# A change to a kernel

A Trainium2 kernel in raw Bass. Each change is traced through the code before it is run; then its result is given, and at the end why.

## The inputs

From the reference program:

~~~python
kernel_name = 'mk_seq_postln_d1_jaxref_r8_0e5d3e'
~~~

The reference program's inputs, by name, type and shape:

~~~text
L0_attn_x: float32 [4, 512, 128]
L0_attn_wq: float32 [128, 128]
L0_attn_wk: float32 [128, 128]
L0_attn_wv: float32 [128, 128]
L0_attn_wgq: float32 [128, 64]
L0_attn_wgk: float32 [128, 64]
L0_attn_wgv: float32 [128, 64]
L0_attn_r_out_w: float32 [64, 128]
L0_attn_gate_local_w: float32 [16, 8]
L0_attn_gate_remote_w: float32 [16, 8]
L0_attn_w_out: float32 [128, 128]
L0_ffn_W1: float32 [8, 128, 512]
L0_ffn_b1: float32 [8, 512]
L0_ffn_W2: float32 [8, 512, 128]
L0_ffn_b2: float32 [8, 128]
~~~

## The kernel

This version passes the check below. Parts that the changes do not touch are left out, as marked.

~~~python
from contextlib import ExitStack
import concourse.bass as bass
from concourse import mybir
ALU = mybir.AluOpType
ACT = mybir.ActivationFunctionType
AX = mybir.AxisListType
F32 = mybir.dt.float32
BF16 = mybir.dt.bfloat16
I32 = mybir.dt.int32
U32 = mybir.dt.uint32
P = 128
NEG = -1.0e30
# ... lines 13 to 15 left out
):
# ... lines 17 to 27 left out
    FC = F // P
    KT_ = S // P
    T = NB * KT_
# ... lines 31 to 54 left out
    with ExitStack() as ctx:
# ... lines 56 to 70 left out
        ident = sb("ident", [P, P])
# ... lines 72 to 93 left out
        Pr = sb("Pr", [P, 2, 3, 512])
# ... lines 95 to 100 left out
        rem = sb("rem", [P, 2, P])
# ... lines 102 to 104 left out
        attT = sb("attT", [P, P])
        y = sb("y", [P, 2, D])
        st = sb("st", [P, 2, 6])
        mv = sb("mv", [P, 2, 2])
        rstd = sb("rstd", [P, 2, 1])
        x1 = sb("x1", [P, T, XW])
        before = sb("before", [P, P], BF16)
        ones = sb("ones", [P, P], BF16)
        eint = sb("eint", [P, 3 * E], I32)
        efl = sb("efl", [P, 3 * E])
        tsum = sb("tsum", [P, KT_])
        near = sb("near", [P, KT_])
        off = sb("off", [P, KT_])
        over = sb("over", [P, KT_])
        frac = sb("frac", [P, KT_])
        onehot = sb("onehot", [P, KT_, E], BF16)
        ranks = sb("ranks", [P, KT_ + 1, E])
        nextrow = sb("nextrow", [P, E])
        cand = sb("cand", [P, KT_, E])
        posf = sb("posf", [P, KT_])
        pos = sb("pos", [P, T], U32)
        padrows = sb("padrows", [P, XW])
        Z = E
        tiles = sb("tiles", [1, 4, Z + E + 1])
        tail_table = sb("tail_table", [1, E], I32)
        full = sb("full", [1, 3, Z + E + 1])
        taken = sb("taken", [1, E])
        tile_scale = sb("tile_scale", [1, 2, E])
        jrow = sb("jrow", [1, 3, ENTRIES])
        jint = sb("jint", [1, 3, ENTRIES], I32)
        reached = sb("reached", [1, ENTRIES, E])
        begun = sb("begun", [1, ENTRIES, E])
        cover = sb("cover", [1, ENTRIES, E])
        gone = sb("gone", [1, FULL])
        base = sb("base", [1, 2, E])
        found1 = sb("found1", [1, 2, FULL])
        found = sb("found", [1, ENTRIES, 4])
        bounds = sb("bounds", [1, 2])
        table1 = sb("table1", [1, 2, FULL], I32)
        table = sb("table", [1, ENTRIES, 4], I32)
        bound_table = sb("bound_table", [1, 2], I32)
        w1_s = sb("w1_s", [P, E + 1, F])
        w2_s = sb("w2_s", [P, E + 1, FC, D])
        b1c = sb("b1c", [P, (E + 1) * FC])
        b2r = sb("b2r", [P, E, D])
        b2s = sb("b2s", [P, E, D])
        xrow = sb("xrow", [P, SLOTS * XW])
        b2q = sb("b2q", [E, D])
        share = sb("share", [E, AHEAD + RESTS])
        pair = sb("pair", [E, E])
        rest_row = sb("rest_row", [1, 2, E])
        fsum = sb("fsum", [P, FULL, D])
        w1f = sb("w1f", [P, WR, 2, F])
        w1a, w1b, w2a, w2b = (sb(n, [P, F]) for n in ("w1a", "w1b", "w2a", "w2b"))
        xs = sb("xs", [P, D])
        xsT = sb("xsT", [P, P])
        ha = sb("ha", [P, FC, P])
        hb = sb("hb", [P, FC, P])
        hc = sb("hc", [P, FC, P])
        xb = sb("xb", [P, D])
        ysum = sb("ysum", [P, D])
        y2 = sb("y2", [P, FULL, D])
        st2 = sb("st2", [P, 6])
        mv2 = sb("mv2", [P, FULL, 2])
        rstd2 = sb("rstd2", [P, FULL])
        yo = sb("yo", [P, FULL, D])
        idx = sb("idx", [P, 1], U32)
        xt = sb("xt", [P, TT, XW])
        xTt = sb("xTt", [P, AHEAD + RESTS])
        ysT = sb("ysT", [P, AHEAD + RESTS])
        y2t = sb("y2t", [P, TT, D])
        st2t = sb("st2t", [P, TT, 6])
        mv2t = sb("mv2t", [P, TT, 2])
        rstd2t = sb("rstd2t", [P, TT])
        yot = sb("yot", [P, TT, D])
        bS = [ctx.enter_context(nc.psum_tensor(f"bS{j}", [P, 1024], F32)) for j in range(2)]
        own = [bS[j][:].rearrange("p (z c) -> p z c", c=256)[:, 0:4:3, :] for j in range(2)]
        bT = bank("bT")
        bV = bank("bV")
        bJ = bank("bJ")
# ... lines 185 to 190 stand in the diff
        slot_hidden = [(ha, bA), (hb, bB), (hc, bX)]
        x_in = [sem(f"x_in{b}") for b in range(NB)]
        xT_in = [sem(f"xT_in{b}") for b in range(NB)]
        first_w_in, mid_w_in, late_w_in = (sem(n) for n in ("first_w_in", "mid_w_in", "late_w_in"))
        ident_ok = sem("ident_ok")
        spare_ok = sem("spare_ok")
        heads_ok = sem("heads_ok")
        masks_ok = sem("masks_ok")
        vconst_ok = sem("vconst_ok")
        pj_ready = sem("pj_ready")
        pj_free = sem("pj_free")
        kx_done = sem("kx_done")
        gk_done = sem("gk_done")
        gv_done = sem("gv_done")
        xp_done = sem("xp_done")
        gates_ok = sem("gates_ok")
        scores, maxed, shifted, exped = ([sem(f"{n}_{j}") for j in ("a", "b", "l")]
                                         for n in ("scores", "maxed", "shifted", "exped"))
        minus_ok = sem("minus_ok")
        rows_ok = sem("rows_ok")
        neg64_ok = sem("neg64_ok")
        latent_ok = sem("latent_ok")
        turned = sem("turned")
        turned_out = sem("turned_out")
        pv_done = sem("pv_done")
        normed = sem("normed")
        remT_up = sem("remT_up")
        remT_out = sem("remT_out")
        rem_up = sem("rem_up")
        gated = sem("gated")
        attT_up = sem("attT_up")
        attT_out = sem("attT_out")
        proj_up = sem("proj_up")
        summed = sem("summed")
        stats = sem("stats")
        ln_done = sem("ln_done")
        dve_step = sem("dve_step")
        pool_step = sem("pool_step")
        stored = sem("stored")
        marked = sem("marked")
        placed = sem("placed")
        scattered = sem("scattered")
        scattered_late = sem("scattered_late")
        w1f_in = [sem(f"w1f_in{j}") for j in range(WR)]
        full_ok = sem("full_ok")
        jrow_ok = sem("jrow_ok")
        ranked = sem("ranked")
        share_ok = sem("share_ok")
        b2q_in = sem("b2q_in")
        first_in = [sem(f"first_in{j}") for j in range(4)]
        half_down = sem("half_down")
        up_a_half = sem("up_a_half")
        up_b_half = sem("up_b_half")
        w2a_ok = sem("w2a_ok")
        w2b_ok = sem("w2b_ok")
        xb_ok = sem("xb_ok")
        w1a_ok = sem("w1a_ok")
        w1b_ok = sem("w1b_ok")
        tail_in = [sem(f"tail_in{t}") for t in range(TT)]
        tail_up = sem("tail_up")
        tail_out = sem("tail_out")
        slot_up = sem("slot_up")
        slot_relu = sem("slot_relu")
        slot_down = sem("slot_down")
        tail_flat = sem("tail_flat")
        tail_back = sem("tail_back")
        tail_y = sem("tail_y")
        tail_bn1 = sem("tail_bn1")
        tail_bn2 = sem("tail_bn2")
        tail_eps = sem("tail_eps")
        tail_rs = sem("tail_rs")
        tail_yo = sem("tail_yo")
        tail_stored = sem("tail_stored")
        pad_ok = sem("pad_ok")
        rest_ok = sem("rest_ok")
        padded = sem("padded")
        tails_ok = sem("tails_ok")
        table_ok = sem("table_ok")
        f_in = sem("f_in")
        b_in = sem("b_in")
# ... lines 271 to 311 left out
        pj = {}
        for use in (first_uses + early_uses + [("V", 0)] + others(0)
                    + [u for t in range(1, T + 3) for u in [("R", NB - 2)] * (t == T - 1) + [("V", t)] * (t < T) + others(t)]):
            pj[use] = len(pj)
        early_bank = {("WG", 0): bS[0][:, 512:1024], ("K", 0): bT, ("Q", 0): bS[1][:, 0:512], ("GQ", 0): bV, ("G", 0): bL}
# ... lines 317 to 355 left out
        def expand(eng, dst, src, mask, n):
            return eng.tensor_tensor(
                dst, src.unsqueeze(1).to_broadcast([src.shape[0], n, src.shape[1]]),
                mask.unsqueeze(2).to_broadcast([src.shape[0], n, src.shape[1]]), ALU.mult)
        @block.sync
        def _(sp):
# ... lines 362 to 376 left out
            for t in range(T):
# ... lines 378 to 380 left out
                if t % KT_ == KT_ - 1 and t // KT_ + 2 < NB:
                    sp.wait_ge(pj_ready, pj[("V", t)] + 1)
# ... lines 383 to 416 left out
            def first_w1(s, to):
                sp.dma_start(to[:].unsqueeze(1),
                             W1[bass.ds((e + s) % E, 1)].rearrange("e p f -> p e f")).then_inc(first_in[s], 16)
            def first_w2(s, to):
                sp.dma_start(to[:].rearrange("p (c d) -> p c d", c=FC),
# ... lines 422 to 443 left out
        def _(pool):
# ... lines 445 to 452 left out
            link(nc.gpsimd.memset(ident[:], 0.0))
            nc.gpsimd.affine_select(out=ident[:], in_=ident[:], compare_op=ALU.not_equal, fill=1.0, base=0,
# ... lines 455 to 520 left out
            def expand_k(t):
                b, k = divmod(t, KT_)
                if k == 0:
                    pool.wait_ge(pj_free, pj[("K", b)] + 1)
                expand(nc.gpsimd, Kx[:, b % 2, :, W + k * P:W + (k + 1) * P], KT[:, b % 2, k * P:(k + 1) * P],
                       slot4[:], 4).then_inc(kx_done, 1)
            def expand_gk(b):
                pool.wait_ge(pj_free, pj[("G", b)] + 1)
# ... lines 529 to 631 left out
            def tail_store(t):
                n = rest_rows(t)
                pool.wait_ge(tail_in[t], 16 * len(REST_TILES[t]))
                pool.wait_ge(tail_yo, t + 1)
                nc.gpsimd.indirect_dma_start(
                    rows_out, bass.IndirectOffsetOnAxis(ap=xt[0:n, t, D:XW].bitcast(U32), axis=0), yot[0:n, t, :], None,
                    bounds_check=T * P - 1, oob_is_err=False).then_inc(tail_stored, 16)
            pool.wait_ge(tail_bn2, 1)
            pool.wait_ge(out_in, last * 16)
            tail_deviation(0)
            tail_store(0)
            for t in range(1, TT):
                tail_deviation(t)
                tail_store(t)
            pool.wait_ge(table_ok, 1)
            pool.wait_ge(out_in, last * 16)
            pool.wait_ge(tail_stored, 16 * TT)
        @block.scalar
        def _(act):
            act.dma_start(first_w[:], first_in_w).then_inc(first_w_in, 16)
            def take(use):
                kind, n = use
                act.wait_ge(pj_ready, pj[use] + 1)
                q = n % 2
                src = early_bank.get(use, bJ)
                if kind == "K":
                    i = nc.scalar.copy(KT[:, q, :], src[:])
                elif kind == "WG":
                    i = nc.scalar.copy(wvg[:, :, 2 * W:VG], src[:, 0:2 * H].unsqueeze(1).to_broadcast([P, 2, 2 * H]))
                elif kind == "Q":
                    i = nc.scalar.copy(QT[:, q, :], src[:])
                elif kind == "GQ":
                    nc.scalar.copy(GQT[0:LD, q, 0:S // 2], src[0:LD, 0:S // 2])
                    i = nc.scalar.copy(GQT[0:LD, q, S // 2:], src[LD:, 0:S // 2])
                elif kind == "R":
                    if n >= 1:
                        act.wait_ge(placed, n)
                    m = (len(chunks[n]) + 1) * E
                    i = nc.scalar.copy(ranks[:].rearrange("p k e -> p (k e)")[:, 0:m], bJ[:, 0:m])
                elif kind == "V":
                    if n < 2:
                        act.wait_ge(vconst_ok, n + 1)
                    else:
                        act.wait_ge(pv_done, 3 * (n - 1))
                    for c in range(2):
                        h = slice(64 * c, 64 * c + 64)
                        e = 2 * W + (1 - c) * 2 * H
                        at = (1 - c) * VG
                        nc.scalar.copy(Vx[h, q, :, :, c * HD:(c + 1) * HD],
                                       bJ[h, at:at + BLK * e].rearrange("p (n e) -> p n e", e=e)[:, :, 0:2 * W].rearrange(
                                           "p n (a d) -> p n a d", d=HD))
                    if n >= 2:
                        act.wait_ge(gates_ok, n - 1)
                    i = nc.scalar.activation(gex[:, q, :], bJ[:, GO:GO + 2 * H], ACT.Exp, scale=-1.0)
                else:
                    if n >= 1:
                        act.wait_ge(gk_done, 2 * n)
                        act.wait_ge(gv_done, n)
                    nc.scalar.mul(GKs[0:LD, q, :], src[0:LD, 0:NL], 1.0 / CH)
                    i = nc.scalar.copy(GVr[:], src[:, NL:NL + KT_ * LD])
                i.then_inc(pj_free, 1)
            def exp(t, j):
                k = t % KT_
                act.wait_ge(shifted[j], t + 1)
                if j == 0:
                    act.wait_ge(shifted[2], t + 1)
                if j == 2:
                    act.wait_ge(shifted[0], t + 1)
                if t >= 2:
                    act.wait_ge(turned, 3 * (t - 2) + j + 1)
                if j < 2:
                    nc.scalar.activation(Pr[:, t % 2, j, :].rearrange("p (z c) -> p z c", z=2), own[j], ACT.Exp,
                                         scale=SCALE).then_inc(exped[j], 1)
                else:
                    n = (k + 1) * P
                    nc.scalar.activation(Pr[:, t % 2, 2, 0:n], bS[0][:, 256:256 + n], ACT.Exp,
                                         scale=SCALE).then_inc(exped[2], 1)
            def turned_copy(t, j):
                u = 3 * t + j
                act.wait_ge(turned, u + 1)
# ... lines 712 to 719 stand in the diff
            def latent_masks(q):
                nc.scalar.copy(GQT[LD:, q, :].rearrange("p (n c) -> p n c", c=CH),
                               ident[LD:, LD:].unsqueeze(2).to_broadcast([LD, NL, CH])).then_inc(latent_ok, 1)
                nc.scalar.copy(
                    GKx[LD:, q, :, :, :],
                    neg64[LD:, :].rearrange("p (m l) -> p m l", l=LB).unsqueeze(2).to_broadcast(
                        [LD, KT_, LH, LB])).then_inc(latent_ok, 1)
            latent_masks(0)
            for use in first_uses + early_uses:
                take(use)
            def relus(dst, src, k, sem_up, bias_of, n, begin=0):
                act.wait_ge(sem_up, k + 1)
                for c in range(begin, n):
                    nc.scalar.activation(dst[:, c, :], src[:, c * P:(c + 1) * P], ACT.Relu,
                                         bias=bias_of(c)).then_inc(relu, 1)
            def columns_copy(k):
# ... lines 736 to 747 stand in the diff
                    take(("V", t))
                if 2 <= t < T + 2:
                    act.wait_ge(remT_up, t - 1)
                    nc.scalar.copy(remT[:], rT).then_inc(remT_out, 1)
                if t == T + 1:
                    for s in (w1a_ok, w1b_ok, w2a_ok, w2b_ok):
                        act.sem_inc(s, FULL + 1)
                    act.sem_inc(half_down, FULL)
# ... lines 756 to 762 stand in the diff
                for use in behind_latent(t):
                    take(use)
                if t < T:
                    exp(t, 2)
                    exp(t, 1)
                for use in behind_remote(t) + behind_weighing(t):
                    take(use)
                if t == 1:
                    latent_masks(1)
            columns_copy(0)
            act.wait_ge(b_in, 16)
            def bias_of(e):
                return lambda c: b1c[:, bass.ds(e * FC + c, 1)]
            def bias_at(e):
                return lambda c: b1c[:, e * FC + c:e * FC + c + 1]
            relus(ha, bA, 0, up_a, bias_of(experts[0]), FC)
            for j in range(FULL):
                if j + 1 < FULL:
                    columns_copy(j + 1)
                    relus(hb, bB, j, up_b, bias_of(experts[j] + 1), FC)
                    relus(ha, bA, j + 1, up_a, bias_of(experts[j + 1]), FC)
                    act.wait_ge(down, j + 1)
                    nc.scalar.copy(fsum[:, j, :], bY[:, 0:D]).then_inc(f_out, 1)
            relus(hb, bB, HEAD, up_b, bias_of(experts[HEAD] + 1), FC // 2)
            columns_copy(FULL)
            relus(hb, bB, HEAD, up_b, bias_of(experts[HEAD] + 1), FC, FC // 2)
            act.wait_ge(down, FULL)
            nc.scalar.copy(fsum[:, HEAD, :], bY[:, 0:D]).then_inc(f_out, 1)
            w1v = w1_s[:].rearrange("p e f -> p (e f)")
            w2v = w2_s[:].rearrange("p e c d -> p (e c d)")
            act.wait_ge(f_in, 32 * (E + 1))
            last1 = load_last1(act)
            kept_expert = first_expert(act, "act_expert")
            def hidden(e, k):
                for c in range(FC):
                    if c % 2 == 0:
                        act.wait_ge(up_a if c else up_a_half, k + 1)
                        act.wait_ge(full_ok, 1)
                    src = bA2 if c >= FC // 2 else bA
                    nc.scalar.activation(ha[:, c, :], src[:, c * P:(c + 1) * P], ACT.Relu,
                                         bias=bias_of(e)(c)).then_inc(relu, 1)
            with act.Fori(FULL, last1) as k:
                hidden(act.snap(kept_expert, min_val=0, max_val=E - 1), k)
                after = load_next(act, k)
                act.reg_mov(kept_expert, after)
                nc.scalar.copy(w1a[:], w1v[:, bass.ds(after * F, F)]).then_inc(w1a_ok, 1)
                act.wait_ge(up_b, k + 1)
                act.wait_ge(full_ok, 1)
                nc.scalar.copy(w1b[:], w1v[:, bass.ds(after * F + F, F)]).then_inc(w1b_ok, 1)
                act.wait_ge(half_down, k + 1)
                act.wait_ge(full_ok, 1)
                nc.scalar.copy(w2a[:], w2v[:, bass.ds(after * F, F)]).then_inc(w2a_ok, 1)
                act.wait_ge(down, k + 1)
                act.wait_ge(full_ok, 1)
                nc.scalar.copy(w2b[:], w2v[:, bass.ds(after * F + F, F)]).then_inc(w2b_ok, 1)
            hidden(act.snap(kept_expert, min_val=0, max_val=E - 1), last1)
            for t in range(TT):
                n = rest_rows(t)
                act.wait_ge(tail_up, t + 1)
                if t == TT - 1:
                    nc.scalar.copy(xTt[:, 0:AHEAD], slot_turn[t][:, n - AHEAD:n])
                nc.scalar.copy(xTt[:, rest_columns(t)], slot_turn[t][:, 0:n]).then_inc(tail_out, 1)
            for i, e in enumerate(ORDER):
                h, src = slot_hidden[i % 3]
                act.wait_ge(slot_up, i + 1)
                if i >= 3:
                    act.wait_ge(slot_down, i - 2)
                n = pass_columns(e)[1]
                for c in range(FC):
                    nc.scalar.activation(h[:, c, 0:n], src[:, c * n:(c + 1) * n], ACT.Relu,
                                         bias=bias_at(e)(c)).then_inc(slot_relu, 1)
        @block.vector
        def _(dve):
            count = [0]
            def link(ins):
                count[0] += 1
                ins.then_inc(dve_step, 1)
                dve.wait_ge(dve_step, count[0])
            nc.vector.memset(spare[:], 1.0).then_inc(spare_ok, 1)
            nc.vector.memset(xT[:, :, 0:W], 0.0)
# ... lines 843 to 850 left out
            for g in range(BLK):
                nc.vector.tensor_copy(
                    ident4[g * W:(g + 1) * W, :, :],
                    ident[g * W:(g + 1) * W, g * W:(g + 1) * W].unsqueeze(1).to_broadcast([W, BLK, W])).then_inc(rows_ok, 1)
# ... lines 855 to 857 left out
            def pooled(b):
                dve.wait_ge(xT_in[b], 16)
                if b >= 2:
                    dve.wait_ge(pj_ready, pj[("G", b - 2)] + 1)
# ... lines 862 to 866 left out
            def gates(t):
                dve.wait_ge(pj_free, pj[("V", t)] + 1)
# ... lines 869 to 886 left out
            def normalise(t):
# ... lines 888 to 898 left out
                nc.vector.tensor_tensor(
                    rem[:, q, 0:LD].rearrange("p (a c d) -> p a c d", c=2, d=HD),
                    pv[:, HP:, 0:2 * HD].rearrange("p a (c d) -> p a c d", c=2),
                    rs[:, q, HP:, :].unsqueeze(3).to_broadcast([P, LP, 2, HD]), ALU.mult).then_inc(normed, 1)
# ... lines 903 to 911 left out
            def residual(t):
# ... lines 913 to 918 left out
                ins.then_inc(summed, 1)
                dve.wait_ge(summed, t + 1)
# ... lines 921 to 949 left out
            def place(c):
                m = KT_
                dve.wait_ge(marked, c + 1)
                if c < NB - 1:
                    dve.wait_ge(pj_free, pj[("R", c)] + 1)
                    r = ranks[:]
                else:
                    dve.wait_ge(ranked, 1)
                    r = bJ[:, 0:(m + 1) * E].rearrange("p (k e) -> p k e", e=E)
# ... lines 959 to 964 left out
            def running(rows):
                src, dst, d = rows[0], rows[1], 1
                while d <= E:
                    link(nc.vector.tensor_tensor(dst[:, Z:], src[:, Z:], src[:, Z - d:Z + E + 1 - d], ALU.add))
                    src, dst, d = dst, (rows[2] if dst is rows[1] else rows[1]), 2 * d
                return src
# ... lines 971 to 1028 left out
            dve.wait_ge(pj_free, pj[("K", 0)] + 1)
# ... lines 1030 to 1033 left out
            nc.vector.memset(rem[:, :, LD:], 0.0)
# ... lines 1035 to 1090 left out
            def column_copy(k):
                dve.wait_ge(xT_up, k + 1)
                dve.wait_ge(up_b, k)
                nc.vector.tensor_copy(xsT[:], bX[:, 0:P]).then_inc(xT_out, 1)
# ... lines 1095 to 1114 left out
            def loop_tile(k, last, wait_store):
                e = dve.snap(kept_expert, min_val=0, max_val=E - 1)
                dve.wait_ge(down, k)
                for c in range(FC):
                    if c % 2 == 0:
                        dve.wait_ge(up_b if c else up_b_half, k + 1)
                    src = bB2 if c >= FC // 2 else bB
                    nc.vector.tensor_scalar(hb[:, c, :], src[:, c * P:(c + 1) * P],
# ... lines 1123 to 1169 left out
        def _(pe):
# ... lines 1171 to 1173 left out
            def fill(use):
                kind, n = use
                if use not in early_bank and use != ("V", 0) and pj[use] >= 1:
                    pe.wait_ge(pj_free, pj[use])
                q = n % 2
                dst = early_bank.get(use, bJ)
                if kind == "WG":
                    pe.wait_ge(mid_w_in, 16)
                    last = mm(dst[:, 0:2 * H], wqT, gmat, start=True, stop=True)
                elif kind == "K":
# ... lines 1184 to 1186 left out
                    last = mm(dst[:], wk_s, xT[:, q, W:], start=True, stop=True)
                elif kind == "Q":
                    last = mm(dst[:], wq_s, xT[:, q, W:], start=True, stop=True)
                elif kind == "GQ":
                    for i in range(2):
                        last = mm(dst[i * LD:(i + 1) * LD, 0:S // 2], wgq_s,
                                  xT[:, q, W + i * S // 2:W + (i + 1) * S // 2], start=True, stop=True)
                elif kind == "R":
# ... lines 1195 to 1197 left out
                    mm(bJ[:, 0:m * E], before[:], oh[:, 0:m * E], start=True, stop=False, skip_group_check=True)
                    for i in range(1, m + 1):
                        last = mm(bJ[:, i * E:(m + 1) * E], ones[:], oh[:, 0:(m + 1 - i) * E], start=False,
                                  stop=(i == m), skip_group_check=True)
                elif kind == "G":
                    pe.wait_ge(xp_done, n + 1)
                    for i in range(LD // W):
                        mm(dst[i * W:(i + 1) * W, 0:NL], wgk_s[:, i * W:(i + 1) * W], xp[:, q, :, 0, :], start=True, stop=True)
                    for m in range(KT_):
                        for i in range(BLK):
                            last = mm(dst[i * W:(i + 1) * W, NL + m * LD:NL + (m + 1) * LD],
                                      xp[:, q, m, :, :].rearrange("p h l -> p (h l)"), wgv_s,
                                      start=True, stop=True)
                else:
                    b, k = divmod(n, KT_)
                    for i in range(BLK):
                        o = k * P + i * W
                        for c in range(2):
                            at = (1 - c) * VG + i * (2 * W + (1 - c) * 2 * H)
                            wide = VG if i == 2 * c + 1 else 2 * W
                            last = mm(bJ[c * 2 * W:(c + 1) * 2 * W, at:at + wide], xT[:, b % 2, o:o + 2 * W],
                                      wvg[:, c, 0:wide], start=True, stop=True)
                last.then_inc(pj_ready, 1)
            def score_rows(t):
                b, k = divmod(t, KT_)
                q = b % 2
                if t == 0:
                    pe.wait_ge(rows_ok, 2 * BLK - 1)
                    pe.wait_ge(masks_ok, 1)
                if k == 0:
                    pe.wait_ge(pj_free, pj[("Q", b)] + 1)
                if t <= 1:
                    pe.wait_ge(kx_done, t + 1)
                elif t >= KT_:
                    pe.wait_ge(kx_done, t - 1)
                if t >= 1:
                    pe.wait_ge(exped[1], t)
                for i in range(BLK):
                    o = k * P + i * W
                    for g in range(BLK):
                        j, z = divmod(g, 2)
                        opens = j == 1 or (z == 1 and k < 2)
                        mm(bS[j][i * W:(i + 1) * W, z * 768:z * 768 + 256],
                           QT[g * W:(g + 1) * W, q, o:o + W], Kx[g * W:(g + 1) * W, q, :, o:o + 2 * W],
                           start=opens, stop=False, skip_group_check=True)
                if k == 0:
                    for g in range(BLK):
                        j, z = divmod(g, 2)
                        rows = slice(g * W, (g + 1) * W)
                        ahead = bS[j][0:W, z * 768:z * 768 + 256].rearrange("p (h c) -> p h c", h=4)[:, :, 0:W]
                        mm(ahead, ident4[rows, 0, :], neg4[rows, 1, 0:W].unsqueeze(1).to_broadcast([W, 4, W]),
                           start=False, stop=False, skip_group_check=True)
                for g in range(BLK):
                    j, z = divmod(g, 2)
                    rows = slice(g * W, (g + 1) * W)
                    last = mm(bS[j][:, z * 768:z * 768 + 256], ident4[rows, :, :].rearrange("p r w -> p (r w)"),
                              neg4[rows, 0, :].unsqueeze(1).to_broadcast([W, 4, 2 * W]),
                              start=False, stop=False, skip_group_check=True)
                    if z == 1:
                        last.then_inc(scores[j], 1)
            def score_latent(t):
                b, k = divmod(t, KT_)
                if k < 2:
                    pe.wait_ge(gk_done, 2 * b + k + 1)
                if k == 0:
                    if b < 2:
                        pe.wait_ge(latent_ok, 2 * b + 2)
                if t >= 1:
                    pe.wait_ge(exped[0], t)
                    pe.wait_ge(exped[2], t)
                for m in range(0, k + 1, 2):
                    n = min(2, k + 1 - m)
                    last = mm(bS[0][:, 256 + m * P:256 + (m + n) * P], GQT[:, b % 2, k * P:(k + 1) * P],
                              GKx[:, b % 2, m:m + n, :, :].rearrange("p m h l -> p (m h l)"),
                              start=True, stop=False, skip_group_check=True)
                last.then_inc(scores[2], 1)
            def take_off(t, j):
                if t == 0 and j == 2:
                    pe.wait_ge(minus_ok, 1)
                pe.wait_ge(maxed[j], t + 1)
                if j != 1:
                    pe.wait_ge(maxed[2 - j], t + 1)
                if j < 2:
                    for z in range(2):
                        last = mm(bS[j][:, z * 768:z * 768 + 256], minus[:],
                                  mx[:, j, 4 * z:4 * z + 4].unsqueeze(2).to_broadcast([P, 4, 2 * W]),
                                  start=False, stop=True, skip_group_check=True)
                else:
                    k = t % KT_
                    for m in range(0, k + 1, 2):
                        n = min(2, k + 1 - m)
                        last = mm(bS[0][:, 256 + m * P:256 + (m + n) * P], minus[:],
                                  mx[:, j, :].unsqueeze(1).unsqueeze(3).to_broadcast([P, n, LH, LB]),
                                  start=False, stop=True, skip_group_check=True)
                last.then_inc(shifted[j], 1)
# ... lines 1293 to 1302 stand in the diff
                pe.wait_ge(turned_out, u + 1)
                if j == 0:
                    pe.wait_ge(pj_free, pj[("V", t)] + 1)
                    if t >= 1:
                        pe.wait_ge(normed, t)
                if j < 2:
                    for c in range(4):
                        a = 4 * j + c
                        for i in range(BLK):
                            last = mm(bV[i * W:(i + 1) * W, a * PW:(a + 1) * PW], PTs[:, j, c, i * W:(i + 1) * W],
                                      Vx[:, q, i, a, :], start=True, stop=True)
                else:
                    b, k = divmod(t, KT_)
                    if k == 0:
                        pe.wait_ge(gv_done, b + 1)
                    for c in range(k + 1):
                        for i in range(BLK):
                            rows = slice(i * W, (i + 1) * W)
                            last = mm(bV[rows, HP * PW:(HP + LP) * PW], PTs[:, j, c, rows],
# ... lines 1322 to 1328 stand in the diff
                n = NB - 1
                pe.wait_ge(marked, n + 1)
                pe.wait_ge(placed, n)
                oh = onehot[:].rearrange("p k e -> p (k e)")
                mm(bJ[:, 0:KT_ * E], before[:], oh, start=True, stop=False, skip_group_check=True)
                for i in range(1, KT_ + 1):
                    last = mm(bJ[:, i * E:(KT_ + 1) * E], ones[:], oh[:, 0:(KT_ + 1 - i) * E], start=False,
                              stop=(i == KT_), skip_group_check=True)
                last.then_inc(ranked, 1)
            def columns(k):
                if isinstance(k, int) and k < FULL:
                    pe.wait_ge(full_in[k], 16)
                    if k >= 1:
                        pe.wait_ge(xT_out, k)
                    nc.tensor.transpose(bX[:, 0:P], xrow[:, k * XW:k * XW + D], ident[:]).then_inc(xT_up, 1)
                else:
                    pe.wait_ge(tile_in, k * 16 + 16)
                    pe.wait_ge(xT_out, k)
                    nc.tensor.transpose(bX[:, 0:P], xs[:], ident[:]).then_inc(xT_up, 1)
            def up(bank_of, k, w, done, half=None):
                pe.wait_ge(xT_out, k + 1)
                for c in range(FC):
                    if c == FC // 2 and half is not None:
                        last.then_inc(half, 1)
                    last = mm(bank_of(c)[:, c * P:(c + 1) * P], w[:, c * P:(c + 1) * P], xsT[:], start=True, stop=True)
                last.then_inc(done, 1)
            w2f = w2_s[:].rearrange("p e c d -> p (e c d)")
            def up_full(j, s):
                if s == 0:
                    pe.wait_ge(w1f_in[j % WR], 32 * (j // WR + 1))
                up(lambda c: bB if s else bA, j, w1f[:, j % WR, s, :], up_b if s else up_a)
            def down_full(j, s):
                if s == 0 and j >= 1:
                    pe.wait_ge(f_out, j)
                h = hb if s else ha
                for c in range(FC):
                    pe.wait_ge(relu, (2 * j + s) * FC + c + 1)
                    last = mm(bY[:, 0:D], h[:, c, :], w2f[:, bass.ds((experts[j] + s) * F + c * P, P)],
                              start=(s == 0 and c == 0), stop=(s == 1 and c == FC - 1))
                if s:
                    last.then_inc(down, 1)
            pe.wait_ge(spare_ok, 1)
            for _ in range(7):
                mm(bL[:], spare[:, 0:P], spare[:], start=True, stop=True)
            pe.wait_ge(ident_ok, 1)
            for use in first_uses + early_uses:
                fill(use)
            for t in range(T + 3):
                if 1 <= t <= T:
                    turn(t - 1, 0)
                if t == 0:
                    pe.wait_ge(pj_free, max(pj[("K", 0)], pj[("WG", 0)]) + 1)
                    fill(("V", 0))
                    keep_busy(4, bT)
                if t < T:
                    score_latent(t)
                if t == T + 2:
                    experts = load_all_experts(pe)
                if t >= 3:
                    pe.wait_ge(gated, t - 2)
                    nc.tensor.transpose(aT, att[:], ident[:]).then_inc(attT_up, 1)
                if t < T:
# ... lines 1391 to 1396 stand in the diff
                    pe.wait_ge(attT_out, t - 2)
                    mm(wO, attT[:], wout_s, start=True, stop=True).then_inc(proj_up, 1)
# ... lines 1399 to 1423 stand in the diff
                    take_off(t, 0)
                for use in behind_latent(t):
                    fill(use)
                if t < T:
                    take_off(t, 1)
# ... lines 1429 to 1444 stand in the diff
            up_full(0, 0)
            up_full(0, 1)
            for j in range(FULL):
                if j + 1 < FULL:
                    columns(j + 1)
                down_full(j, 0)
                if j + 1 < FULL:
                    up_full(j + 1, 0)
                else:
                    columns(FULL)
                down_full(j, 1)
                if j == 0:
                    rank_last()
                if j + 1 < FULL:
                    up_full(j + 1, 1)
                if j == FULL - 2:
                    last = load_bound(pe)
            pe.wait_ge(summed, T)
            pe.wait_ge(placed, NB)
            pe.wait_ge(first_in[0], 16)
            pe.wait_ge(first_in[1], 16)
            with pe.Fori(FULL, last) as k:
                pe.wait_ge(w1a_ok, k + 1)
                up(lambda c: bA2 if c >= FC // 2 else bA, k, w1a, up_a, up_a_half)
                pe.wait_ge(w1b_ok, k + 1)
                up(lambda c: bB2 if c >= FC // 2 else bB, k, w1b, up_b, up_b_half)
                pe.wait_ge(y_ok, k)
                pe.wait_ge(first_in[2], 16)
                pe.wait_ge(w2a_ok, k + 1)
                by_act = k * FC + FULL * FC
                for c in range(FC):
                    pe.wait_ge(relu, by_act + c + 1)
                    i = mm(bL[:, 0:D], ha[:, c, :], w2a[:, c * P:(c + 1) * P], start=(c == 0), stop=False)
                i.then_inc(half_down, 1)
                columns(k + 1)
                pe.wait_ge(first_in[3], 16)
                pe.wait_ge(w2b_ok, k + 1)
                for c in range(FC):
                    pe.wait_ge(relu_b, k * FC + c + 1)
                    i = mm(bL[:, 0:D], hb[:, c, :], w2b[:, c * P:(c + 1) * P], start=False, stop=(c == FC - 1))
                i.then_inc(down, 1)
            HF = P // 2
            def slot_pass_up(i):
                e = ORDER[i]
                dst = slot_hidden[i % 3][1]
                if i >= 3:
                    pe.wait_ge(slot_relu, FC * (i - 2))
                pe.wait_ge(tail_out, max(tile_of(e), tile_of((e - 1) % E)) + 1)
                if i == 2:
                    pe.wait_ge(xT_out, last + 1)
                first, n = pass_columns(e)
                for c in range(FC):
                    for h in range(2):
                        last_up = mm(dst[h * HF:(h + 1) * HF, c * n:(c + 1) * n],
                                     w1_s[:, e, c * P + h * HF:c * P + (h + 1) * HF], xTt[:, first:first + n],
                                     start=True, stop=True)
                last_up.then_inc(slot_up, 1)
            def slot_pass_down(i):
                e = ORDER[i]
                hid = slot_hidden[i % 3][0]
                before_e = (e - 1) % E
                parts = [(before_e, 0, REST[before_e] + REST[e])]
                if tile_of(before_e) != tile_of(e):
                    parts = [(before_e, 0, REST[before_e]), (e, REST[before_e], REST[e])]
                for c in range(FC):
                    pe.wait_ge(slot_relu, FC * i + c + 1)
                    for g, q, n in parts:
                        t = tile_of(g)
                        at = rest_at[g] - rest_columns(t).start
                        for h in range(2):
                            last_down = mm(slot_sum[t][h * HF:(h + 1) * HF, at:at + n],
                                           w2_s[:, e, c, h * HF:(h + 1) * HF], hid[:, c, q:q + n],
                                           start=False, stop=False, skip_group_check=True)
                last_down.then_inc(slot_down, 1)
            def slot_biases(t):
                mm(slot_sum[t][:, 0:rest_rows(t)], b2q[:], share[:, rest_columns(t)], start=True, stop=False,
                   skip_group_check=True)
            def turn_back(t):
                n = rest_rows(t)
                pe.wait_ge(tail_flat, t + 1)
# ... lines 1525 to 1528 left out
                nc.tensor.transpose(slot_back[t][0:n, 0:D],
                                    ysT[:, rest_columns(t)], ident[:]).then_inc(tail_back, 1)
# ... lines 1531 to 1533 left out
            for t in range(TT):
                n = rest_rows(t)
                pe.wait_ge(tail_in[t], 16 * len(REST_TILES[t]))
                nc.tensor.transpose(slot_turn[t][:, 0:n], xt[0:n, t, 0:D], ident[0:n, 0:n]).then_inc(tail_up, 1)
# ... lines 1538 to 1595 left out
~~~

## The check

Each version is built for the chip and then run in the instruction-level simulator with its race detector on. The run must end, and the outputs must be finite and agree with the reference within bounds. A version can fail by a data race, a semaphore race, a deadlock, NaN or inf, wrong values, a read of memory that it has not written, or a refusal by the build. The simulator fills memory that was never written with NaN and refuses most reads of bytes that still belong to an earlier tile. The race detector takes semaphore waits and drains, with what follows from them, as order. Queue order serves between TensorE's matmuls and transposes, except in the row-tile case below; on another engine it does not order a compute instruction's write after an earlier compute instruction's read, whatever the distance. It also counts as data races, when nothing orders them, two engines on one PSUM bank and 32-partition quadrant, reads included; two matmuls from different row tiles of one tiling mode into one bank and quadrant; and two Pool instructions in which different Q7 cores both read or both write the same 16 partitions, the cores being counted from each operand's start partition. A wait on an engine's compute instruction covers its earlier compute instructions. Most reads of SBUF or PSUM bytes last written under another tensor's name are refused, padding included.

## Change 1, to the kernel above

~~~diff
--- before.py
+++ after.py
@@ -185,6 +185,7 @@
         bL = bank("bL")
         rT, rM, aT, wO = (bL[:, i * P:(i + 1) * P] for i in range(4))
         bA, bB, bX, bY, bA2, bB2 = bS[0][:, 0:512], bS[0][:, 512:1024], bS[1][:, 0:512], bV, bJ, bT
+        last_turns = [bT, bJ, bX]
         slot_sum = [bS[1][:, 512:1024], bV, bT]
         slot_turn = [bV, bT, bJ]
         slot_back = [bJ, bL, bJ]
@@ -712,8 +713,9 @@
                 if t >= 1:
                     act.wait_ge(pv_done, u - 2)
                 m = 4 if j < 2 else t % KT_ + 1
+                src = last_turns[j] if t == T - 1 else bT
                 nc.scalar.copy(PTs[:, j, 0:m, :],
-                               bT[:, 0:m * P].rearrange("p (c q) -> p c q", c=m)).then_inc(turned_out, 1)
+                               src[:, 0:m * P].rearrange("p (c q) -> p c q", c=m)).then_inc(turned_out, 1)
             act.wait_ge(ident_ok, 1)
             nc.scalar.activation(warm[:], ident[0:1, 0:1], ACT.Exp)
             act.wait_ge(neg64_ok, 1)
@@ -736,12 +738,17 @@
                 act.wait_ge(xT_up, k + 1)
                 nc.scalar.copy(xsT[:], bX[:, 0:P]).then_inc(xT_out, 1)
             for t in range(T + 3):
+                if t == T:
+                    turned_copy(T - 1, 0)
                 if t >= 3:
                     act.wait_ge(attT_up, t - 2)
                     nc.scalar.copy(attT[:], aT).then_inc(attT_out, 1)
                 for j in range(2):
-                    if 1 <= t <= T:
+                    if 1 <= t < T:
                         turned_copy(t - 1, j)
+                if t == T:
+                    turned_copy(T - 1, 1)
+                    turned_copy(T - 1, 2)
                 if t == T - 1:
                     take(("R", NB - 2))
                 if t < T:
@@ -756,7 +763,7 @@
                     act.sem_inc(up_a_half, FULL)
                     act.sem_inc(up_b_half, FULL)
                     experts = load_all_experts(act)
-                if 1 <= t <= T:
+                if 1 <= t < T:
                     turned_copy(t - 1, 2)
                 if t < T:
                     exp(t, 0)
@@ -1293,10 +1300,11 @@
             def turn(t, j):
                 u = 3 * t + j
                 pe.wait_ge(exped[j], t + 1)
-                if u >= 1:
+                if u >= 1 and not (t == T - 1 and j > 0):
                     pe.wait_ge(turned_out, u)
+                to = last_turns[j] if t == T - 1 else bT
                 for c in range(4 if j < 2 else t % KT_ + 1):
-                    last = nc.tensor.transpose(bT[:, c * P:(c + 1) * P], Pr[:, t % 2, j, c * P:(c + 1) * P], ident[:])
+                    last = nc.tensor.transpose(to[:, c * P:(c + 1) * P], Pr[:, t % 2, j, c * P:(c + 1) * P], ident[:])
                 last.then_inc(turned, 1)
             def weigh(t, j):
                 u, q = 3 * t + j, t % 2
@@ -1322,7 +1330,12 @@
                                       GVx[:, b % 2, c, :, :].rearrange("p a w -> p (a w)"), start=(c == 0),
                                       stop=(c == k), skip_group_check=True)
                 last.then_inc(pv_done, 1)
-            def keep_busy(n, dst=bJ):
+            def turn_remote(t):
+                pe.wait_ge(normed, t - 1)
+                if t >= 3:
+                    pe.wait_ge(summed, t - 2)
+                nc.tensor.transpose(rT, rem[:, t % 2, :], ident[:]).then_inc(remT_up, 1)
+            def keep_busy(n, dst=bB):
                 for _ in range(n):
                     mm(dst[:, 0:256], spare[:, 0:P], spare[:, 0:256], start=True, stop=True)
             def rank_last():
@@ -1391,6 +1404,11 @@
                     score_rows(t)
                 if t == 0:
                     keep_busy(8, bT)
+                if t == T:
+                    pe.wait_ge(pj_free, pj[("V", T - 1)] + 1)
+                    turn(T - 1, 1)
+                    turn(T - 1, 2)
+                    turn_remote(T)
                 if t >= T + 1:
                     keep_busy(4)
                 if t >= 3:
@@ -1399,25 +1417,25 @@
                 if t == T + 2:
                     columns(0)
                     keep_busy(5)
+                if 1 <= t < T:
+                    turn(t - 1, 1)
                 if 1 <= t <= T:
-                    turn(t - 1, 1)
                     weigh(t - 1, 0)
                 if t == T - 1:
                     fill(("R", NB - 2))
                 if 1 <= t < T:
                     fill(("V", t))
                 if t == T:
-                    keep_busy(2)
+                    keep_busy(4)
                 if 1 <= t <= T:
                     weigh(t - 1, 1)
-                if t >= T:
-                    keep_busy((4 if t == T else 6) if t < T + 2 else 0)
-                if 2 <= t < T + 2:
-                    pe.wait_ge(normed, t - 1)
-                    if t >= 3:
-                        pe.wait_ge(summed, t - 2)
-                    nc.tensor.transpose(rT, rem[:, t % 2, :], ident[:]).then_inc(remT_up, 1)
-                if 1 <= t <= T:
+                if t == T:
+                    keep_busy(3)
+                if t == T + 1:
+                    keep_busy(2)
+                if 2 <= t < T + 2 and t != T:
+                    turn_remote(t)
+                if 1 <= t < T:
                     turn(t - 1, 2)
                 if t < T:
                     take_off(t, 2)
@@ -1429,16 +1447,18 @@
                 if 2 <= t < T + 2:
                     if t == 2:
                         pe.wait_ge(late_w_in, 16)
-                    if t >= T:
+                    if t == T + 1:
                         keep_busy(4)
                     pe.wait_ge(remT_out, t - 1)
                     mm(rM, remT[:], rout_s, start=True, stop=True).then_inc(rem_up, 1)
                 if t == T + 1:
-                    keep_busy(11)
+                    keep_busy(9)
                 for use in behind_remote(t):
                     fill(use)
                 if 1 <= t <= T:
                     weigh(t - 1, 2)
+                if t == T:
+                    keep_busy(16)
                 for use in behind_weighing(t):
                     fill(use)
             pe.wait_ge(f_in, 32 * (E + 1))
~~~

### Trace

1. The hunks in order.
- Names: `last_turns = [bT, bJ, bX]`; bX is `bS[1][:, 0:512]`, the first bank of bS[1].
- `turned_copy`: at t == T-1 it reads `last_turns[j]`; writes PTs, increments `turned_out`.
- Scalar loop: at t == T, copy 0 moves ahead of the attT copy, and copies 1 and 2 follow it.
- Scalar loop: the later copy 2 is limited to t < T.
- `turn`: at T-1 the transposes go to bT, bJ, bX; the `turned_out` wait goes for j > 0.
- `turn_remote` is factored out; the `keep_busy` default moves from bJ to bB (`bS[0][:, 512:1024]`).
- PE loop at t == T: a wait on `pj_free`, turns 1 and 2, and `turn_remote(T)` are inserted ahead of the wO matmul.
- PE loop: the old places of turns 1 and 2 are limited to t < T, and the old remote turn skips t == T; filler counts change.
- Filler around rM and after `weigh(t - 1, 2)` changes.

2. Does turn (T-1, 0) overwrite bT before its last reader? It has u = 3(T-1), and j == 0 keeps `pe.wait_ge(turned_out, u)`. That covers the copy of (T-2, 2). Closed by that wait.

3. Does turn (T-1, 1) overwrite live projection data in bJ? `pe.wait_ge(pj_free, pj[("V", T - 1)] + 1)` stands ahead of it, so Scalar has finished V(T-1) and every earlier use. Whether `others(T-1)` adds a use behind V(T-1) depends on lines left out. The next printed bJ writer is `rank_last`, after `weigh(T-1, 1)` has waited `turned_out` at 3T-1. Nothing printed breaks this.

4. Does turn (T-1, 2) overwrite scores in bX? Scores of part 1 occupy bS[1] columns 0:256 and 768:1024, and their last reader is `exp(T-1, 1)`. Turn (T-1, 1) waits `exped[1]` at T before turn (T-1, 2) is issued. The next bX writer is `columns(0)` at T+2, after `weigh(T-1, 2)` has waited `turned_out` at 3T. Closed on both sides. All three destinations are fp32 PSUM from fp32 Pr, at most four blocks of 128 columns: 512 fp32, one 2 KiB bank, the limit the Trainium skill gives in "PSUM — Partial Sum Buffer".

5. Does the filler in bB meet a reader? bB holds latent columns 512:768 and own columns 768:1024 of bS[0]. The first filler with the default bank comes at t == T, behind turns 0, 1 and 2, which wait `exped[0..2]` at T. The Vector maxima precede the `maxed` waits in `take_off`. Scalar reads bB next in `relus(hb, bB, 0, ...)`, after `up_b`, which follows the last filler. Closed.

6. Scalar's order at t == T: it waits `turned` at 3T-2, copies part 0, waits `attT_up` at T-2, copies attT, then waits `turned` at 3T-1 and 3T. PE issues turn 0, the aT transpose, turn 1, turn 2. The orders agree. PTs: copy (T-1, j) waits `pv_done` at u-2 = 3(T-2)+j+1, which is `weigh(T-2, j)`, issued in iteration T-1. No cycle here.

7. `turn_remote(T)` waits `normed` at T-1 and `summed` at T-2. `normed` belongs to the remote output of tile T-2, whose last weigh is in iteration T-1, so that wait can be met, provided Vector reaches it.

8. Who raises `summed` to T-2? `residual(t)` increments it once and then executes `dve.wait_ge(summed, t + 1)`. Therefore T-2 means that the instruction of residual(T-3) that increments `summed` has finished. The residual of a tile needs that tile's projection wO, whose signal is `proj_up`.

9. Projections by hand. The printed code is `if t >= 3: pe.wait_ge(attT_out, t - 2)` then `mm(wO, attT[:], wout_s, ...).then_inc(proj_up, 1)`.
- Iteration 3: `proj_up` becomes 1, for tile 0; the old remote turn comes later in that iteration and waits `summed` at 1. It can be met.
- A middle iteration t = 5: `proj_up` becomes 3; the later remote turn waits `summed` at 3. It can be met.
- Iteration T-1: `proj_up` becomes T-3; the wait is `summed` at T-3. It can be met.
- Iteration T, after the change: on reaching `turn_remote(T)`, `proj_up` is still T-3, while the wait asks `summed` at T-2. Tile T-3's projection is the very next wO matmul, below the inserted block.
- Iteration T+1: the remote turn is again behind wO, `proj_up` T-1, wait T-1. It could be met if reached.

10. Is wO truly behind the block? The diff and the printed kernel give `keep_busy(8, bT)`, the inserted `if t == T:`, `if t >= T + 1: keep_busy(4)`, then `if t >= 3: pe.wait_ge(attT_out, t - 2)` and the wO matmul. The wait blocks PE's instruction stream, so that matmul cannot be issued while PE stands at `summed`. The Trainium skill ("TensorE: Matmul & The Clock Gate") gives only LDWEIGHTS as pulled ahead, with matmuls in program order, so no reordering saves it.

11. Could residual(T-3) run without that projection? Its lines 913 to 918, where a `proj_up` wait would sit, are left out. The printed counts still pin the dependence: `gated` and `attT_up` at T-2 belong to tile T-3, and `proj_up` reaches T only at iteration T+2, matching the final `pe.wait_ge(summed, T)`. The wait on `summed` at t-2 also fits its purpose: rT and wO share bL, and Vector must finish reading wO of tile t-3 before PE writes rT. A residual that ran ahead of its projection would add an old wO, so the passing kernel must have held it back.

12. The cycle: PE at `summed >= T-2` waits on Vector's residual(T-3); Vector waits on `proj_up` T-2; that increment sits behind PE's wait. Scalar then stops at `remT_up` T-1, Pool later on. No other printed increment of `summed` exists; the `sem_inc` calls at T+1 touch only the ok and half semaphores.

13. Remaining places: `turn_remote(T+1)` and the rM matmul keep their `remT_out` wait. The new fillers follow waits already traced. `weigh(T-1, 0)` waits `turned_out` at 3T-2, which Scalar can give. No earlier fault appears.

14. Weighing: the new bank reuse is ordered as far as the printed lines show, and iterations up to T-1 are unchanged in effect. At t == T, PE is expected to block before its own wO matmul, on every schedule. The forecast is a deadlock; the remaining doubt is the unseen body of `residual`.

Verdict before the run: it deadlocks (chance of passing: 4 in 100).

### Result

The version deadlocked.

~~~text
DeadlockException: Deadlock detected!
simulate(): machine quiescent with 22 timeline(s) still parked — deadlock:
  core 0 I-118: parked on SemWait { wait: SyncWait { sync_type: semaphore, id: 163, ant_name: Some("full_ok"), wait_mode: sem_ge_imm, wait_value: Some(1), wait_reg: None }, receive_overhead_ns: 0 }
  core 0 I-1349: parked on SemWait { wait: SyncWait { sync_type: semaphore, id: 143, ant_name: Some("remT_up"), wait_mode: sem_ge_imm, wait_value: Some(15), wait_reg: None }, receive_overhead_ns: 8 }
  core 0 I-2573: parked on SemWait { wait: SyncWait { sync_type: semaphore, id: 149, ant_name: Some("proj_up"), wait_mode: sem_ge_imm, wait_value: Some(14), wait_reg: None }, receive_overhead_ns: 11 }
  core 0 I-5039: parked on SemWait { wait: SyncWait { sync_type: semaphore, id: 150, ant_name: Some("summed"), wait_mode: sem_ge_imm, wait_value: Some(14), wait_reg: None }, receive_overhead_ns: 29 }
  core 0 I-661: parked on SemWait { wait: SyncWait { sync_type: semaphore, id: 151, ant_name: Some("stats"), wait_mode: sem_ge_imm, wait_value: Some(14), wait_reg: None }, receive_overhead_ns: 35 }
[cut]
~~~

## Trying a fix

Steps 9 to 12 found it: `turn_remote(T)` parks PE on `summed` at 14 (T = 16), while the `proj_up` wait at 14 needs the later wO matmul; `remT_up` at 15 follows. The repair returns this turn behind wO and `weigh(t - 1, 1)`. The message is cut.

~~~diff
--- before.py
+++ after.py
@@ -1409,5 +1409,4 @@
                     turn(T - 1, 1)
                     turn(T - 1, 2)
-                    turn_remote(T)
                 if t >= T + 1:
                     keep_busy(4)
@@ -1434,5 +1433,5 @@
                 if t == T + 1:
                     keep_busy(2)
-                if 2 <= t < T + 2 and t != T:
+                if 2 <= t < T + 2:
                     turn_remote(t)
                 if 1 <= t < T:
~~~

At iteration T the wO matmul now raises `proj_up` to T-2 before PE asks for `summed`, and its `attT_out` wait also keeps the rT write off Scalar's read of aT in bL. Scalar needs `remT_up` only after all three `turned_copy` calls, which fits. The early turns 1 and 2 stay in bJ and bX. The risk left is an unseen Vector or Pool reader of bJ, bX or bB that the deadlock hid. Chance of passing: 88 in 100.

The patched version passed the check.

The deadlock and the pass together bear out that wO must be issued before `turn_remote(T)`; the patched version was not run on a chip. The patch cures the fault and gives up the early remote turn, while turns 1 and 2 stay early. Its place after `weigh(t - 1, 1)` is later than the cycle needs; straight behind wO was not tried. Of the forecast's "unseen Vector or Pool reader", Pool drops out, since GpSimd cannot access PSUM. Filler counts were not tested alone.

## Why change 1 failed

The deciding rule comes from the code: a wait in one engine's stream must not need an increment issued later in that stream. Before the change the same wait on `summed` stood behind the wO matmul of its own iteration. On a chip. The same version would hang too, since the Trainium skill lets TensorE pull only LDWEIGHTS ahead and keeps matmuls in program order.

The trace in hindsight. Steps 8 to 10 and 12 decided it, and they hold. Step 11 inferred the `proj_up` wait in `residual` from left-out lines; the timeline parked on `proj_up` supports it. Step 3 left uses behind V(T-1) to unseen lines; the patched version keeps turns 1 and 2 in the early block, so the check accepts the bJ and bX reuse there, as it does the bB filler of step 5. Step 13 is wrong in one detail: `turn_remote` has no `remT_out` wait, only those on `normed` and `summed`. The rM matmul alone waits on `remT_out`, and the one of iteration T stands ahead of `turn_remote(T+1)` in PE's stream, so the verdict is untouched. The pass showed no second fault.

To carry over. When a block with a semaphore wait is moved earlier in one engine's loop, count what the awaited semaphore can have reached by then, and follow its producer back to see whether it needs an instruction the same engine issues only after the wait.
